# A change to a kernel

A Trainium2 kernel in raw Bass. Each change is traced through the code before it is run; then its result is given, and at the end why.

## The reference

~~~python
import numpy as np
import jax
import jax.numpy as jnp
def _softmax(x, axis=-1):
    return jax.nn.softmax(x, axis=axis)
def _gelu(x):
    return jax.nn.gelu(x, approximate=True)
def _silu(x):
    return jax.nn.silu(x)
def _sigmoid(x):
    return jax.nn.sigmoid(x)
def _layernorm(x, axis=-1, eps=1e-05):
    m = jnp.mean(x, axis=axis, keepdims=True)
    v = jnp.var(x, axis=axis, keepdims=True)
    return (x - m) / jnp.sqrt(v + eps)
def _scatter_add(tgt, idx, src, axis=0):
    return tgt.at[idx].add(src)
def _segment_sum(src, seg, n):
    return jax.ops.segment_sum(src, seg, n)
kernel_name = 'mk_gnn_preln_d2_gnn_r8_18cc71'
def setup_inputs(seed: int=0):
    np.random.seed(seed)
    _w = jnp.asarray
    def _rec_inputs():
        import jax
        import jax.numpy as jnp
        _gk = jax.random.key(seed)
        x = -0.0005121 + 1.001 * jax.random.normal(jax.random.fold_in(_gk, 1), (6250, 64), jnp.float32)
        _s = jax.random.randint(jax.random.fold_in(_gk, 2), (100000,), 0, 6250, jnp.int32)
        _d = jax.random.randint(jax.random.fold_in(_gk, 3), (100000,), 0, 6250, jnp.int32)
        _loop = jnp.arange(6250, dtype=jnp.int32)
        src = jnp.concatenate([_s, _d, _loop])
        dst = jnp.concatenate([_d, _s, _loop])
        _o = jnp.argsort(dst, stable=True)
        src = src[_o]
        dst = dst[_o]
        edge_attr_128 = -8.16379e-05 + 0.999858 * jax.random.normal(jax.random.fold_in(_gk, 12), (206250, 128), jnp.float32)
        edge_attr_64 = 0.000189758 + 1.00013 * jax.random.normal(jax.random.fold_in(_gk, 13), (206250, 64), jnp.float32)
        return (x, src, dst, edge_attr_128, edge_attr_64)
    x, src, dst, edge_attr_128, edge_attr_64 = _rec_inputs()
    def _L0_gnn_setup():
        import jax, jax.numpy as jnp
        import numpy as np
        N, E, RBF_DIM, DIM = (6250, 100000, 128, 64)
        BETA, THRESH = (0.5, 14.0)
        def softplus_b05(x):
            z = BETA * x
            safe = jnp.where(z > THRESH, 0.0, z)
            return jnp.where(z > THRESH, x, 1.0 / BETA * jnp.log1p(jnp.exp(safe)))
        key = jax.random.key(seed)
        ks = jax.random.split(key, 10)
        s = 0.02
        return {'new_node': jax.random.normal(ks[0], (N, DIM), jnp.float32), 'rbf': jax.random.normal(ks[1], (E, RBF_DIM), jnp.float32), 'edge_f': jax.random.normal(ks[2], (E, DIM), jnp.float32), 'src': jax.random.randint(ks[3], (E,), 0, N, jnp.int32), 'dst': jax.random.randint(ks[4], (E,), 0, N, jnp.int32), 'W1': jax.random.normal(ks[5], (RBF_DIM, DIM), jnp.float32) * s, 'b1': jnp.zeros((DIM,), jnp.float32), 'W2': jax.random.normal(ks[6], (DIM, DIM), jnp.float32) * s, 'b2': jnp.zeros((DIM,), jnp.float32), 'W3': jax.random.normal(ks[7], (DIM, DIM), jnp.float32) * s, 'b3': jnp.zeros((DIM,), jnp.float32)}
    _L0_gnn_all = _L0_gnn_setup()
    _L0_gnn_in = {k: v for k, v in _L0_gnn_all.items() if k in ('W1', 'b1', 'W2', 'b2', 'W3', 'b3')}
    del _L0_gnn_all
    def _L1_gnn_setup():
        import jax, jax.numpy as jnp
        import numpy as np
        N_NODES = 6250
        N_EDGES = 100000
        IN_C = 64
        key = jax.random.key(seed)
        ks = jax.random.split(key, 7)
        c2 = 2 * IN_C
        return {'features': jax.random.normal(ks[0], (N_NODES, IN_C), dtype=jnp.float32), 'W_lin': jax.random.normal(ks[1], (c2, c2), dtype=jnp.float32) / np.sqrt(c2), 'b_lin': jax.random.normal(ks[2], (c2,), dtype=jnp.float32) * 0.01, 'W_out': jax.random.normal(ks[3], (IN_C, c2), dtype=jnp.float32) / np.sqrt(c2), 'b_out': jax.random.normal(ks[4], (IN_C,), dtype=jnp.float32) * 0.01, 'src': jax.random.randint(ks[5], (N_EDGES,), 0, N_NODES, dtype=jnp.int32), 'dst': jax.random.randint(ks[6], (N_EDGES,), 0, N_NODES, dtype=jnp.int32)}
    _L1_gnn_all = _L1_gnn_setup()
    _L1_gnn_in = {k: v for k, v in _L1_gnn_all.items() if k in ('W_lin', 'b_lin', 'W_out', 'b_out')}
    del _L1_gnn_all
    return {'x': x, 'src': src, 'dst': dst, 'edge_attr_128': edge_attr_128, 'edge_attr_64': edge_attr_64, 'L0_gnn_W1': _L0_gnn_in['W1'], 'L0_gnn_b1': _L0_gnn_in['b1'], 'L0_gnn_W2': _L0_gnn_in['W2'], 'L0_gnn_b2': _L0_gnn_in['b2'], 'L0_gnn_W3': _L0_gnn_in['W3'], 'L0_gnn_b3': _L0_gnn_in['b3'], 'L1_gnn_W_lin': _L1_gnn_in['W_lin'], 'L1_gnn_b_lin': _L1_gnn_in['b_lin'], 'L1_gnn_W_out': _L1_gnn_in['W_out'], 'L1_gnn_b_out': _L1_gnn_in['b_out']}
def reference(x, src, dst, edge_attr_128, edge_attr_64, L0_gnn_W1, L0_gnn_b1, L0_gnn_W2, L0_gnn_b2, L0_gnn_W3, L0_gnn_b3, L1_gnn_W_lin, L1_gnn_b_lin, L1_gnn_W_out, L1_gnn_b_out):
    import jax
    import jax.numpy as jnp
    def _L0_gnn_ref(new_node, rbf, edge_f, src, dst, W1, b1, W2, b2, W3, b3):
        import jax, jax.numpy as jnp
        import numpy as np
        N, E, RBF_DIM, DIM = (6250, 100000, 128, 64)
        BETA, THRESH = (0.5, 14.0)
        def softplus_b05(x):
            z = BETA * x
            safe = jnp.where(z > THRESH, 0.0, z)
            return jnp.where(z > THRESH, x, 1.0 / BETA * jnp.log1p(jnp.exp(safe)))
        h = softplus_b05(rbf @ W1 + b1) @ W2 + b2
        edge_f_new = edge_f @ W3 + b3
        m = new_node[src] * h + edge_f_new
        out = jax.ops.segment_sum(m, dst, num_segments=N)
        return out
    def _L1_gnn_ref(features, W_lin, b_lin, W_out, b_out, src, dst):
        import jax, jax.numpy as jnp
        import numpy as np
        N_NODES = 6250
        N_EDGES = 100000
        IN_C = 64
        n_nodes = features.shape[0]
        ef = jnp.concatenate([features[src], features[dst]], axis=-1)
        att = jax.nn.relu(ef @ W_lin.T + b_lin)
        mx = jax.ops.segment_max(att, dst, num_segments=n_nodes)
        ex = jnp.exp(att - mx[dst])
        den = jax.ops.segment_sum(ex, dst, num_segments=n_nodes)
        alpha = ex / den[dst]
        new_features = jax.ops.segment_sum(alpha * ef, dst, num_segments=n_nodes)
        return new_features @ W_out.T + b_out
    h = jnp.maximum(_layernorm(x, axis=-1), 0.0)
    x = x + _L0_gnn_ref(h, edge_attr_128, edge_attr_64, src, dst, L0_gnn_W1, L0_gnn_b1, L0_gnn_W2, L0_gnn_b2, L0_gnn_W3, L0_gnn_b3)
    h = jnp.maximum(_layernorm(x, axis=-1), 0.0)
    x = x + _L1_gnn_ref(h, L1_gnn_W_lin, L1_gnn_b_lin, L1_gnn_W_out, L1_gnn_b_out, src, dst)
    return x
_drawn_inputs = setup_inputs
def setup_inputs(seed=0):
    import zlib
    import numpy as np
    out = dict(_drawn_inputs(seed))
    spreads = {'L0_gnn_b1': (0.0, 0.352), 'L0_gnn_b2': (0.0, 0.1), 'L0_gnn_b3': (0.0, 0.1)}
    factors = {'edge_attr_128': 3.826,
     'L0_gnn_W1': 3.846,
     'L1_gnn_W_lin': 48.051,
     'L1_gnn_b_lin': 64.0,
     'L1_gnn_b_out': 34.852}
    for name, (base, spread) in spreads.items():
        noise = np.random.default_rng([zlib.crc32(name.encode()), seed]).standard_normal(out[name].shape)
        drawn = base * np.exp(spread * noise) if base else spread * noise
        out[name] = jnp.asarray(drawn.astype(out[name].dtype))
    for name, factor in factors.items():
        out[name] = (out[name] * factor).astype(out[name].dtype)
    return out
~~~

## The kernel

This version passes the check below. Parts that the changes do not touch are left out, as marked.

~~~python
import concourse.bass as bass
from concourse import mybir
from contextlib import ExitStack
P = 128
NODES, EDGES = 6250, 206250
C = 64
RBF = 128
K = 26
CHUNKS = 62
T = K * CHUNKS
EDGES_PAD = P * T
NB = 49
NODES_PAD = P * NB
# ... lines 14 to 16 left out
ROW = 496
# ... lines 18 to 22 left out
LAG = 6
SECTIONS = [(0, 12), (12, 24), (24, 36), (36, 44), (44, NB)]
SETUP_SECTIONS = [(0, 20), (20, 40), (40, NB)]
# ... lines 26 to 35 stand in the diff
i32 = mybir.dt.int32
ALU = mybir.AluOpType
ACT = mybir.ActivationFunctionType
# ... lines 39 to 41 left out
class Chain:
    def __init__(self, eng, sem):
        self.eng, self.sem, self.n = eng, sem, 0
    def step(self, ins):
        self.n += 1
        ins.then_inc(self.sem, 1)
        return self.n
    def then_wait(self, ins):
        self.eng.wait_ge(self.sem, self.step(ins))
def ends_in(nc, ch, s, m, sel):
    for w in range(TURNS):
        ch.step(nc.vector.tensor_scalar(sel[:, w * WB:(w + 1) * WB, :], m.turn_node[:, :, :], float(w * WB), m.carried[:, 0:1],
                                        ALU.add, ALU.is_equal))
def quads_of(n, sections=SECTIONS):
    return [u for u, (b0, _) in enumerate(QUADS) if section_of(b0, sections) == n]
def size(j):
    return min(GROUP, K - j % GROUPS * GROUP)
def over_channels(ap, n=C):
    return ap.unsqueeze(1).to_broadcast([ap.shape[0], n, ap.shape[1]])
def over_last(ap, n=C):
    return ap.unsqueeze(2).to_broadcast([ap.shape[0], ap.shape[1], n])
def flat(ap):
    return ap.rearrange("p c t -> p (c t)")
def variance(nc, chain, act_asks, x, xc, sq, mean, var):
    chain.then_wait(nc.vector.tensor_reduce(mean, x, AX.X, ALU.add))
    chain.then_wait(nc.vector.tensor_scalar(mean, mean, 1.0 / C, None, ALU.mult))
    chain.then_wait(nc.vector.tensor_tensor(xc, x, over_last(mean), ALU.subtract))
    chain.then_wait(nc.vector.tensor_tensor(sq, xc, xc, ALU.mult))
    chain.then_wait(nc.vector.tensor_reduce(var, sq, AX.X, ALU.add))
    nc.vector.tensor_scalar(var, var, 1.0 / C, EPS, ALU.mult, ALU.add).then_inc(act_asks, 1)
# ... lines 72 to 75 left out
def setup_phase(nc, d, s, m):
    with ExitStack() as ctx:
        sb = lambda name, shape, dt=fp32: ctx.enter_context(nc.sbuf_tensor(name, shape, dt))
# ... lines 79 to 83 left out
        def _(sp):
            x_rows = d.x.rearrange("(p b) c -> p b c", b=NB)
            for n, (b0, b1) in enumerate(SETUP_SECTIONS):
# ... lines 87 to 94 left out
            for n, (b0, b1) in enumerate(SETUP_SECTIONS):
# ... lines 96 to 101 left out
            nc.gpsimd.iota(m.ident_i[:, :], [[1, P]], base=0, channel_multiplier=-1).then_inc(s.iota_ready, 1)
            nc.gpsimd.iota(m.early.turn_i[:, :, :], [[1, WB], [NB, P]], base=0, channel_multiplier=0).then_inc(s.iota_ready, 1)
            nc.gpsimd.iota(m.early.table_row_i[:, :], [[1, RC]], base=0, channel_multiplier=RC).then_inc(s.iota_ready, 1)
# ... lines 105 to 110 stand in the diff
            act.dma_start(m.b23_f[:, C:2 * C], d.b3.unsqueeze(0).to_broadcast([3, C])).then_inc(s.w_in, 16)
            def square(n):
                b0, b1 = SETUP_SECTIONS[n]
# ... lines 114 to 116 left out
            for n, (b0, b1) in enumerate(SETUP_SECTIONS):
# ... lines 118 to 122 left out
        def _(dve):
            ch = Chain(dve, s.setup_dve)
            nc.vector.memset(m.w23[:, :], 0.0).then_inc(s.w23_zero, 1)
            ch.step(nc.vector.memset(m.early.table_i[0:1, 0, :], 0))
            def centre(n):
# ... lines 128 to 130 left out
                ch.then_wait(nc.vector.tensor_reduce(mean, m.x[:, b0:b1, :], AX.X, ALU.add))
                ch.then_wait(nc.vector.tensor_scalar(mean, mean, 1.0 / C, None, ALU.mult))
                nc.vector.tensor_tensor(xc[:, b0:b1, :], m.x[:, b0:b1, :], over_last(mean), ALU.subtract).then_inc(s.xc1_ready, 1)
            def spread(n):
# ... lines 135 to 137 left out
                ch.then_wait(nc.vector.tensor_reduce(var, sq[:, b0:b1, :], AX.X, ALU.add))
                nc.vector.tensor_scalar(var, var, 1.0 / C, EPS, ALU.mult, ALU.add).then_inc(s.var1_ready, 1)
# ... lines 140 to 152 left out
    ch = Chain(dve, s.prepare_dve)
# ... lines 154 to 175 left out
    for part, r in ((m.b23_mid, 1), (m.b23_lo, 2)):
# ... lines 177 to 188 left out
    ch = Chain(dve, s.table_dve)
# ... lines 190 to 200 left out
def sum_phase(nc, d, s, m):
    with ExitStack() as ctx:
        sb = lambda name, shape, dt=fp32: ctx.enter_context(nc.sbuf_tensor(name, shape, dt))
        pb = lambda name, shape: ctx.enter_context(nc.psum_tensor(name, shape, fp32))
# ... lines 205 to 208 left out
        rows = sb("rows1", [P, K, C])
        g = [sb(f"h_src{q}", [P, K, C]) for q in range(2)]
        idx = [sb(f"idx1_{q}", [P, K], i32) for q in range(2)]
        mask = [sb(f"mask1_{q}", [P, C, K + 1]) for q in range(2)]
# ... lines 213 to 224 left out
        tail_ps, link_ps = turned[:, 0:P], turned[:, P:2 * P]
        carry_ps = pb("carry_ps", [P, BANK])[:, 0:C]
# ... lines 227 to 234 left out
        def _(sp):
# ... lines 236 to 245 left out
            def load_sources(i, q, first):
                if not first:
                    sp.wait_ge(s.gather1_in[q], 16 * K * i)
                sp.dma_start(idx[q][:, :], d.src_rows[:, bass.ds((i * 2 + q) * K, K)]).then_inc(s.idx1_in[q], 16)
            def store(k):
                sp.wait_ge(s.rows1_ready, k + 1)
                sp.dma_start(s1_rows[:, bass.ds(k * K, K), :], rows[:, :, :]).then_inc(s.rows1_stored, 16)
# ... lines 253 to 276 left out
        def _(pool):
            def gather(i, q, first, last=False):
                if not first:
                    pool.wait_ge(s.msg_ready, i * PAIR_G + (q - 1) * GROUPS)
                pool.wait_ge(s.idx1_in[q], 16 * (i + 1))
                pool.sem_inc(s.idx1_seen, 1)
                for t in range(K):
                    arrived = s.last_in[t // GROUP] if last else s.gather1_in[q]
                    nc.gpsimd.indirect_dma_start(g[q][:, t, :], None, d.h1_tab,
                                                 bass.IndirectOffsetOnAxis(idx[q][:, t:t + 1], 0)).then_inc(arrived, 16)
# ... lines 287 to 294 left out
        def _(pe):
# ... lines 296 to 318 left out
            def search(w, b, first):
# ... lines 320 to 323 left out
                for c in range(RC):
                    for part in (m.early.table_hi, m.early.table_lo):
                        last = nc.tensor.matmul(found[b % 2][:, 0:ROW + 1], below[:, c, b * P:(b + 1) * P], part[:, c, :],
# ... lines 327 to 512 left out
def node_phase(nc, d, s, m):
    with ExitStack() as ctx:
        sb = lambda name, shape, dt=fp32: ctx.enter_context(nc.sbuf_tensor(name, shape, dt))
        pb = lambda name, shape: ctx.enter_context(nc.psum_tensor(name, shape, fp32))
# ... lines 517 to 533 left out
        def _(pool):
            for n, (b0, b1) in enumerate(SECTIONS):
                for b in range(b0, b1):
                    nc.gpsimd.indirect_dma_start(agg[:, b, :], None, d.s1,
                                                 bass.IndirectOffsetOnAxis(m.last_i[:, b:b + 1], 0)).then_inc(s.agg_in[n], 16)
            for u, (b0, b1) in enumerate(QUADS):
                pool.wait_ge(s.ab_out, u + 1)
                for b in range(b0, b1):
                    nc.gpsimd.indirect_dma_start(d.v, bass.IndirectOffsetOnAxis(m.start_i[:, b:b + 1], 0), bd[:, b, :], None,
# ... lines 543 to 545 left out
        def _(sp):
# ... lines 547 to 549 left out
            sp.dma_start(wab[C:C + 1, C:2 * C], d.b_lin[0:C].unsqueeze(0)).then_inc(s.wab_in, 16)
            sp.dma_start(wo2[:, :], d.wout_t[C:2 * C, :]).then_inc(s.wab_in, 16)
            sp.dma_start(m.bo[:, :], d.b_out.unsqueeze(0).to_broadcast([P, C])).then_inc(s.bo_in, 16)
            for n, (b0, b1) in enumerate(SECTIONS):
# ... lines 554 to 561 stand in the diff
            def output_half(u):
                c0, c1 = QUADS[u]
                act.wait_ge(s.ho_ready, u + 1)
                for b in range(c0, c1):
                    last = nc.scalar.activation(ho[:, b, :], car[u % 2][:, (b - c0) * C:(b - c0 + 1) * C], ACT.Copy, scale=m.has[:, b:b + 1])
                last.then_inc(s.ho_out, 1)
            act.wait_ge(s.h2t_ones, 2)
            u = 0
            for n, (b0, b1) in enumerate(SECTIONS):
# ... lines 571 to 573 left out
                nc.scalar.copy(tab[:, b0:b1, C:2 * C], h2[:, b0:b1, :]).then_inc(s.tab_h2, 1)
                while u < len(QUADS) and QUADS[u][1] <= b1:
# ... lines 576 to 579 left out
                    nc.scalar.copy(h2t[u % 2][0:C, 0:w], turn[u % 2][:, 0:w]).then_inc(s.h2t_ready, 1)
# ... lines 581 to 586 left out
        def _(pe):
            pe.wait_ge(s.wab_in, 64)
            def turn_quad(u):
# ... lines 590 to 593 left out
                for b in range(b0, b1):
                    last = nc.tensor.transpose(turn[u % 2][:, (b - b0) * P:(b - b0 + 1) * P], h2[:, b, :], m.ident[:, :])
                last.then_inc(s.turned2, 1)
            def product(u):
# ... lines 598 to 604 left out
                for b in range(b0, b1):
                    at = (b - b0) * P
                    last = nc.tensor.matmul(ab[u % 2][:, at:at + P], h2t[u % 2][:, at:at + P], wab[:, :], start=True, stop=True)
                last.then_inc(s.ab_ready, 1)
                for b in range(b0, b1):
                    at = b - b0
                    last = nc.tensor.matmul(car[u % 2][:, at * C:(at + 1) * C], h2t[u % 2][0:C, at * P:(at + 1) * P], wo2[:, :],
                                            start=True, stop=True)
                last.then_inc(s.ho_ready, 1)
            def carried(u):
# ... lines 615 to 618 left out
                for b in range(b0, b1):
                    last = nc.tensor.matmul(ring[u % 4][:, (b - b0) * (C + 1):(b - b0 + 1) * (C + 1)], ends[:, b, :], m.carry1[:, :],
# ... lines 621 to 631 left out
        def _(dve):
# ... lines 633 to 636 left out
            def normalise(n):
                b0, b1 = SECTIONS[n]
                part = slice(b0, b1)
                dve.wait_ge(s.agg_in[n], 16 * (b1 - b0))
                ch.then_wait(nc.vector.tensor_tensor(agg[:, part, :], agg[:, part, :], over_last(m.has[:, part]), ALU.mult))
                ch.then_wait(nc.vector.tensor_tensor(m.x[:, part, :], m.x[:, part, :], agg[:, part, :], ALU.add))
                variance(nc, ch, s.var2_ready, m.x[:, part, :], xc[:, part, :], h2[:, part, :], stat[:, b0:b1], stat[:, NB + b0:NB + b1])
            def add_half(n):
                b0, b1 = SECTIONS[n]
                dve.wait_ge(s.ho_out, quads_of(n)[-1] + 1)
                ch.then_wait(nc.vector.tensor_tensor(m.x[:, b0:b1, :], m.x[:, b0:b1, :], ho[:, b0:b1, :], ALU.add))
# ... lines 648 to 657 left out
            dve.sem_inc(s.ends_ready, 1)
            for u, (b0, b1) in enumerate(QUADS):
                dve.wait_ge(s.car1_ready, u + 1)
                quad = ring[u % 4][:, 0:(b1 - b0) * (C + 1)].rearrange("p (b c) -> p b c", c=C + 1)
                ch.step(nc.vector.tensor_tensor(m.x[:, b0:b1, :], m.x[:, b0:b1, :], quad[:, :, 0:C], ALU.add))
                ch.step(nc.vector.tensor_scalar(m.keep[:, b0:b1], quad[:, :, C], -1.0, 1.0, ALU.mult, ALU.add))
                dve.wait_ge(s.node_dve, ch.n)
                dve.sem_inc(s.car1_used, 1)
            normalise(0)
            for n, (b0, b1) in enumerate(SECTIONS):
# ... lines 668 to 674 left out
            ch.step(nc.vector.tensor_tensor(m.keep2[:, :], m.keep[:, :], m.has[:, :], ALU.mult))
            dve.wait_ge(s.node_dve, ch.n)
def softmax_phase(nc, d, s, m):
# ... lines 678 to 702 stand in the diff
        mm, e_car = sb("mm", [P, C]), sb("e_car", [P, C])
        carry = sb("carry2", [P, 3, C])
# ... lines 705 to 769 stand in the diff
                    act.wait_ge(s.rows2_stored, 16 * k)
                nc.scalar.copy(rows[:, :, 0:C], den[:, :, 1:].rearrange("p c t -> p t c")).then_inc(s.den_copied, 1)
                nc.scalar.copy(rows[:, :, C:2 * C], num[:, :, 1:].rearrange("p c t -> p t c")).then_inc(s.num_copied, 1)
                act.wait_ge(s.den_copied, k + 1)
                act.wait_ge(s.num_copied, k + 1)
                act.sem_inc(s.rows2_ready, 1)
# ... lines 776 to 782 stand in the diff
            act.wait_ge(s.mask2_zero, 2)
            spread(0, 0, True)
            spread(1, 1, True)
            pair(0, True, False)
            with act.Fori(1, LASTP) as i:
                pair(i, False, False)
            pair(LASTP, False, True)
            def exp_of(ap, n):
                act.wait_ge(s.exp_asked, n)
                nc.scalar.activation(ap, ap, ACT.Exp).then_inc(s.exp_answered, 1)
# ... lines 793 to 796 left out
        @block.vector
        def _(dve):
# ... lines 799 to 810 stand in the diff
            dve.wait_ge(s.open_turned, 1)
            ch.step(nc.vector.tensor_copy(open_h2t[0:C, :], open_ps[0:C, 0:P]))
# ... lines 813 to 889 stand in the diff
            ch.then_wait(nc.vector.tensor_tensor_scan(open_t[:, 0, 1:], tl[:, 3, :], tl[:, 0, :], 0.0, ALU.mult, ALU.max))
            ch.then_wait(nc.vector.tensor_tensor(w_old[:, :], open_t[:, 0, 0:P], open_t[:, 0, 1:], ALU.subtract))
            nc.vector.tensor_scalar(w_old[:, :], w_old[:, :], 0.0, None, ALU.min).then_inc(s.exp_asked, 1)
            nc.vector.tensor_tensor(w_new[:, :], tl[:, 0, :], open_t[:, 0, 1:], ALU.subtract).then_inc(s.exp_asked, 1)
            dve.wait_ge(s.exp_answered, 2)
            ch.then_wait(nc.vector.tensor_tensor(w_old[:, :], w_old[:, :], tl[:, 3, :], ALU.mult))
            for r in (1, 2):
                ch.then_wait(nc.vector.tensor_tensor(tl[:, r, :], tl[:, r, :], w_new[:, :], ALU.mult))
                ins = nc.vector.tensor_tensor_scan(open_t[:, r, 1:], w_old[:, :], tl[:, r, :], 0.0, ALU.mult, ALU.add)
# ... lines 899 to 903 left out
            ch.then_wait(nc.vector.tensor_copy(carry[:, :, :], carry_ps[:, :, :]))
            ch.then_wait(nc.vector.tensor_tensor(mm[:, :], m.seg_m[:, :], carry[:, 0, :], ALU.max))
            nc.vector.tensor_tensor(m.fix[:, 0, :], m.seg_m[:, :], mm[:, :], ALU.subtract).then_inc(s.exp_asked, 1)
            nc.vector.tensor_tensor(e_car[:, :], carry[:, 0, :], mm[:, :], ALU.subtract).then_inc(s.exp_asked, 1)
            dve.wait_ge(s.exp_answered, 4)
            nc.vector.tensor_tensor(m.fix[:, 1:3, :], carry[:, 1:3, :], e_car[:, :].unsqueeze(1).to_broadcast([P, 2, C]),
                                    ALU.mult).then_inc(s.fix_ready, 1)
        @block.tensor
        def _(pe):
            pe.wait_ge(s.open_row_in, 16)
            nc.tensor.transpose(open_ps[0:C, 0:P], open_row[:, C:2 * C], m.ident[:, :]).then_inc(s.open_turned, 1)
# ... lines 915 to 920 stand in the diff
            nc.tensor.transpose(tail_ps[:, 3, :], m.link[:, 0:1].to_broadcast([P, C]), m.ident[:, :]).then_inc(s.tail2_turned, 1)
            pe.wait_ge(s.open2_ready, 1)
            for r in range(3):
                last = nc.tensor.transpose(carry_ps[:, r, :], open_t[:, r, 0:P], m.ident[0:C, 0:C])
            last.then_inc(s.carry2_turned, 1)
def end_phase(nc, d, s, m):
    with ExitStack() as ctx:
        sb = lambda name, shape, dt=fp32: ctx.enter_context(nc.sbuf_tensor(name, shape, dt))
        pb = lambda name, shape: ctx.enter_context(nc.psum_tensor(name, shape, fp32))
# ... lines 930 to 935 left out
        nft = [sb(f"nft{q}", [C, BANK]) for q in range(2)]
        turn = [pb(f"turn3_{q}", [P, BANK]) for q in range(2)]
        prod = [pb(f"prod{q}", [P, BANK]) for q in range(2)]
        car = [pb(f"car2_{q}", [P, BANK]) for q in range(4)]
# ... lines 940 to 949 left out
        def _(pool):
            for n, (b0, b1) in enumerate(END_SECTIONS):
                for b in range(b0, b1):
                    nc.gpsimd.indirect_dma_start(agg[:, b, :], None, d.s2,
                                                 bass.IndirectOffsetOnAxis(m.last_i[:, b:b + 1], 0)).then_inc(s.agg2_in[n], 16)
        @block.tensor
        def _(pe):
# ... lines 957 to 959 left out
            def carried(u):
# ... lines 961 to 963 left out
                for b in range(b0, b1):
                    last = nc.tensor.matmul(car[u % 4][:, (b - b0) * C:(b - b0 + 1) * C], ends[:, b, :], m.fix[:, 0, :], start=True, stop=True)
# ... lines 966 to 968 left out
                for b in range(b0, b1):
                    last = nc.tensor.matmul(turn[u % 2][:, (b - b0) * 2 * C:(b - b0 + 1) * 2 * C], ends[:, b, :],
                                            m.fix[:, 1:3, :].rearrange("p r c -> p (r c)"), start=True, stop=True)
                last.then_inc(s.addend_ready, 1)
            def turn_quad(u):
# ... lines 974 to 979 left out
                for b in range(b0, b1):
                    last = nc.tensor.transpose(turn[u % 2][0:C, (b - b0) * P:(b - b0 + 1) * P], nf[:, b, :], m.ident[:, :])
                last.then_inc(s.turned3, 1)
            def product(u):
# ... lines 984 to 987 left out
                for b in range(b0, b1):
                    last = nc.tensor.matmul(prod[u % 2][:, (b - b0) * C:(b - b0 + 1) * C],
# ... lines 990 to 1057 left out
class Semaphores:
    def __init__(self, sem):
# ... lines 1060 to 1073 left out
        self.first_masked = sem("first_masked")
# ... lines 1075 to 1131 left out
        self.vct_ready = sem("vct_ready")
        self.v_in = sem("v_in")
        self.mx_ready = sem("mx_ready")
        self.rows2_ready = sem("rows2_ready")
        self.rows2_stored = sem("rows2_stored")
        self.q_ready = sem("q_ready")
        self.w_ready = sem("w_ready")
        self.mask2_ready = sem("mask2_ready")
        self.b_ready = sem("b_ready")
        self.arg_ready = sem("arg_ready")
        self.step_ready = sem("step_ready")
        self.pw_ready = sem("pw_ready")
        self.wt_ready = sem("wt_ready")
# ... lines 1145 to 1149 left out
        self.b_carry = sem("b_carry")
        self.z2_ready = sem("z2_ready")
        self.m_carry = sem("m_carry")
        self.d_carry = sem("d_carry")
        self.n_carry = sem("n_carry")
# ... lines 1155 to 1165 left out
        self.exp_asked = sem("exp_asked")
        self.exp_answered = sem("exp_answered")
# ... lines 1168 to 1174 stand in the diff
        self.rows1_stored = sem("rows1_stored")
        self.step_raw = sem("step_raw")
        self.zeros_ready = sem("zeros_ready")
        self.rbf_in = [sem(f"rbf_in{q}") for q in range(2)]
        self.ef_in = [sem(f"ef_in{q}") for q in range(2)]
# ... lines 1180 to 1186 stand in the diff
        self.x_in = [sem(f"x_in{n}") for n in range(len(SETUP_SECTIONS))]
        self.agg_in = [sem(f"agg_in{n}") for n in range(len(SECTIONS))]
class Dram:
    def __init__(self, nc, x, src, dst_ext, dst_rows, rbf_t, ef_t, W1, b1, W2, b2, W3, b3, wlin_t, b_lin, wout_t, b_out, out):
        self.x = x
        self.src_rows = src.rearrange("(p t) -> p t", t=T)
# ... lines 1193 to 1211 left out
        self.tab2 = nc.dram_tensor("tab2", [NODES_PAD, 2 * C], fp32).ap()
        self.s2 = nc.dram_tensor("s2", [EDGES_PAD, 2 * C], fp32).ap()
class Resident:
    def __init__(self, sb):
        self.x = sb("x_sb", [P, NB, C])
        self.node_i = sb("node_i", [P, NB], i32)
        self.same = sb("same", [P, T])
        self.ident = sb("ident", [P, P])
        self.ident_i = sb("ident_i", [P, P], i32)
# ... lines 1221 to 1223 left out
        self.has = sb("has", [P, NB])
        self.tmp = sb("tmp", [P, NB])
        self.last_i = sb("last_i", [P, NB], i32)
        self.start_i = sb("start_i", [P, NB], i32)
        self.d0 = sb("d0", [P, 1])
        self.d0_i = sb("d0_i", [P, 1], i32)
        self.turn_node = sb("turn_node", [P, WB, P])
        self.first = sb("first", [P, T])
        self.carried = sb("carried", [P, 1])
        self.carry1 = sb("carry1", [P, C + 1])
# ... lines 1234 to 1240 stand in the diff
        self.tail2 = sb("tail2", [P, 3, C])
        self.w1h = sb("w1h", [RBF, C])
# ... lines 1243 to 1255 left out
class Early:
    def __init__(self, sb):
        self.dst_i = sb("dst_i", [P, T + 2], i32)
        self.dst_f = sb("dst_f", [P, T + 2])
        self.ends = sb("ends", [P, 1])
        self.table_i = sb("table_i", [RP, RC + 1, ROW], i32)
# ... lines 1262 to 1272 left out
        sb = lambda name, shape, dt=fp32: ctx.enter_context(nc.sbuf_tensor(name, shape, dt))
# ... lines 1274 to 1287 left out
    def padded(a, rows, fill=0):
# ... lines 1289 to 1293 left out
    before = np.concatenate([np.full((1,), -1, dst_pad.dtype), dst_pad[:-1]])
    after = np.concatenate([dst_pad[1:], np.full((1,), -1, dst_pad.dtype)])
# ... lines 1296 to 1314 left out
~~~

## The check

Each version is built for the chip and then run in the instruction-level simulator with its race detector on. The run must end, and the outputs must be finite and agree with the reference within bounds. A version can fail by a data race, a semaphore race, a deadlock, NaN or inf, wrong values, a read of memory that it has not written, or a refusal by the build. The simulator fills memory that was never written with NaN and refuses most reads of bytes that still belong to an earlier tile. The race detector takes semaphore waits and drains, with what follows from them, as order. Queue order serves between TensorE's matmuls and transposes, except in the row-tile case below; on another engine it does not order a compute instruction's write after an earlier compute instruction's read, whatever the distance. It also counts as data races, when nothing orders them, two engines on one PSUM bank and 32-partition quadrant, reads included; two matmuls from different row tiles of one tiling mode into one bank and quadrant; and two Pool instructions in which different Q7 cores both read or both write the same 16 partitions, the cores being counted from each operand's start partition. A wait on an engine's compute instruction covers its earlier compute instructions. Most reads of SBUF or PSUM bytes last written under another tensor's name are refused, padding included.

## Change 1, to the kernel above

~~~diff
--- before.py
+++ after.py
@@ -26,10 +26,15 @@
 END_SECTIONS = [(0, 8), (8, 16), (16, 24), (24, 32), (32, 40), (40, 44), (44, 48), (48, NB)]
 QUADS = [(b, min(b + 4, NB)) for b in range(0, NB, 4)]
 SKIP = EDGES_PAD + 1
+K2 = 31
+CHUNKS2 = T // K2
+BLOCKS = 4
+CB = C // BLOCKS
 EPS = 1e-5
 BANK = 512
 assert EDGES <= EDGES_PAD and NODES < NODES_PAD and RP * RC * ROW == EDGES_PAD
 assert 2 <= LAG < GROUPS
+assert K2 * CHUNKS2 == T and CHUNKS2 % 2 == 0 and CB * (K2 + 1) == BANK
 assert CHUNKS % 2 == 0 and ROW < BANK and TURNS * WB == NB and 2 * WB <= PAIR_G and TURNS + 1 < CHUNKS // 2 - 1
 fp32 = mybir.dt.float32
 bf16 = mybir.dt.bfloat16
@@ -105,6 +110,7 @@
         @block.scalar
         def _(act):
             act.dma_start(m.w1_raw[:, :], d.W1).then_inc(s.w_in, 16)
+            act.dma_start(m.sources[:, :], d.src_rows).then_inc(s.sources_in, 16)
             act.dma_start(m.w2_raw[:, :], d.W2).then_inc(s.w_in, 16)
             act.dma_start(m.b1_raw[:, :], d.b1.rearrange("(c o) -> c o", o=1)).then_inc(s.w_in, 16)
             act.dma_start(m.b23_f[:, 0:C], d.b2.unsqueeze(0).to_broadcast([3, C])).then_inc(s.w_in, 16)
@@ -554,8 +560,6 @@
                 sp.wait_ge(s.ab_out, [c0 < b1 <= c1 for c0, c1 in QUADS].index(True) + 1)
                 sp.wait_ge(s.tab_h2, n + 1)
                 sp.dma_start(d.tab2.rearrange("(p b) c -> p b c", b=NB)[:, b0:b1, :], tab[:, b0:b1, :]).then_inc(s.tab_stored, 16)
-            for q in range(2):
-                sp.dma_start(m.idx2[q][:, :], d.src_rows[:, q * K:(q + 1) * K]).then_inc(s.idx2_in[q], 16)
             sp.wait_ge(s.tab_stored, 16 * len(SECTIONS))
         @block.scalar
         def _(act):
@@ -678,25 +682,26 @@
     with ExitStack() as ctx:
         sb = lambda name, shape, dt=fp32: ctx.enter_context(nc.sbuf_tensor(name, shape, dt))
         pb = lambda name, shape: ctx.enter_context(nc.psum_tensor(name, shape, fp32))
-        g = [sb(f"ah_src{q}", [P, K, 2 * C]) for q in range(2)]
-        idx = m.idx2
-        vin = sb("vin", [P, K, C])
-        rows = sb("rows2", [P, K, 2 * C])
-        unit = lambda name: sb(name, [P, C, K + 1])
+        K1 = K2 + 1
+        g = [sb(f"ah_src{q}", [P, K2, 2 * C]) for q in range(2)]
+        vin = sb("vin", [P, K2, C])
+        rows = sb("rows2", [P, K2, 2 * C])
+        unit = lambda name: sb(name, [P, C, K1])
         mask = [unit(f"mask2_{q}") for q in range(2)]
-        vct = [unit(f"vct{q}") for q in range(2)]
-        bexp, zb = unit("bexp"), unit("zb")
-        mx = [unit(f"mx{q}") for q in range(2)]
-        pw = [unit(f"pw{q}") for q in range(2)]
-        wt = [unit(f"wt{q}") for q in range(2)]
-        qs, den, num = unit("qs"), unit("den"), unit("num")
-        fm, fm_max = sb("fm", [P, C, K]), sb("fm_max", [P, C])
+        b_run = [unit(f"b_run{q}") for q in range(2)]
+        mx, pw, qs, den, num = unit("mx"), unit("pw"), unit("qs"), unit("den"), unit("num")
+        fm, fm_max = sb("fm", [P, C, K2]), sb("fm_max", [P, C])
+        zb_ps = pb("zb_ps", [P, C * K1])
+        wt_ps = pb("wt_ps", [P, C * K1])
+        zb = zb_ps[:, :].rearrange("p (c t) -> p c t", t=K1)
+        wt = wt_ps[:, :].rearrange("p (c t) -> p c t", t=K1)
+        blocks = [slice(n * CB, (n + 1) * CB) for n in range(BLOCKS)]
         open_row = sb("open_row", [P, 2 * C])
         open_h2t = sb("open_h2t", [C + 1, P])
         wb = sb("wb", [C + 1, C])
-        open_ps = pb("open_ps", [P, BANK])
-        tail_ps = pb("tail2_ps", [C, 4, P])
-        carry_ps = pb("carry2_ps", [P, BANK])[:, 0:3 * C].rearrange("p (r c) -> p r c", c=C)
+        open_ps = wt_ps[:, 0:BANK]
+        tail_ps = zb_ps[0:C, 0:BANK].rearrange("p (r n) -> p r n", n=P)
+        carry_ps = zb_ps[:, BANK:BANK + 3 * C].rearrange("p (r c) -> p r c", c=C)
         tl = sb("tl", [C, 4, P])
         open_t = sb("open2_t", [C, 3, P + 1])
         w_old, w_new = sb("w_old", [C, P]), sb("w_new", [C, P])
@@ -705,65 +710,54 @@
         block = ctx.enter_context(nc.Block())
         s2_rows = d.s2.rearrange("(p t) c -> p t c", t=T)
         v_rows = d.v.rearrange("(p t) c -> p t c", t=T)
-        LASTP = CHUNKS // 2 - 1
+        LASTP = CHUNKS2 // 2 - 1
         @block.sync
         def _(sp):
-            def load_sources(i, q):
-                sp.wait_ge(s.gather2_in[q], 16 * K * i)
-                sp.dma_start(idx[q][:, :], d.src_rows[:, bass.ds((i * 2 + q) * K, K)]).then_inc(s.idx2_in[q], 16)
-            def load_b(k, first):
-                if not first:
+            def load_b(k):
+                if k:
                     sp.wait_ge(s.vct_ready, k)
-                sp.dma_start(vin[:, :, :], v_rows[:, bass.ds(k * K, K), :]).then_inc(s.v_in, 16)
+                sp.dma_start(vin[:, :, :], v_rows[:, k * K2:(k + 1) * K2, :]).then_inc(s.v_in, 16)
             def store(k):
                 sp.wait_ge(s.rows2_ready, k + 1)
-                sp.dma_start(s2_rows[:, bass.ds(k * K, K), :], rows[:, :, :]).then_inc(s.rows2_stored, 16)
+                sp.dma_start(s2_rows[:, k * K2:(k + 1) * K2, :], rows[:, :, :]).then_inc(s.rows2_stored, 16)
             sp.dma_start(wb[0:C, :], d.wlin_t[C:2 * C, 0:C]).then_inc(s.wb_in, 16)
             sp.dma_start(wb[C:C + 1, :], d.b_lin[0:C].unsqueeze(0)).then_inc(s.wb_in, 16)
-            load_b(0, True)
-            load_b(1, False)
-            with sp.Fori(0, LASTP) as i:
-                for q in range(2):
-                    load_sources(i + 1, q)
-                    load_b(i * 2 + q + 2, False)
-                    store(i * 2 + q)
-            store(CHUNKS - 2)
-            store(CHUNKS - 1)
-            sp.wait_ge(s.rows2_stored, 16 * CHUNKS)
+            load_b(0)
+            load_b(1)
+            for k in range(CHUNKS2):
+                if k + 2 < CHUNKS2:
+                    load_b(k + 2)
+                store(k)
+            sp.wait_ge(s.rows2_stored, 16 * CHUNKS2)
         @block.gpsimd
         def _(pool):
-            def gather(i, q, first):
-                if not first:
-                    pool.wait_ge(s.q_ready, i * 2 + q - 1)
-                pool.wait_ge(s.idx2_in[q], 16 * (i + 1))
-                pool.sem_inc(s.idx2_seen, 1)
-                for t in range(K):
-                    nc.gpsimd.indirect_dma_start(g[q][:, t, :], None, d.tab2,
-                                                 bass.IndirectOffsetOnAxis(idx[q][:, t:t + 1], 0)).then_inc(s.gather2_in[q], 16)
             nc.gpsimd.indirect_dma_start(open_row[:, :], None, d.tab2,
                                          bass.IndirectOffsetOnAxis(m.d0_i[:, 0:1], 0)).then_inc(s.open_row_in, 16)
-            gather(0, 0, True)
-            gather(0, 1, True)
-            with pool.Fori(1, CHUNKS // 2) as i:
-                gather(i, 0, False)
-                gather(i, 1, False)
+            pool.wait_ge(s.sources_in, 16)
+            for k in range(CHUNKS2):
+                if k >= 2:
+                    pool.wait_ge(s.q_ready, BLOCKS * (k - 1))
+                for t in range(K2):
+                    nc.gpsimd.indirect_dma_start(g[k % 2][:, t, :], None, d.tab2,
+                                                 bass.IndirectOffsetOnAxis(m.sources[:, k * K2 + t:k * K2 + t + 1], 0)).then_inc(s.gather2_in[k % 2], 16)
         @block.scalar
         def _(act):
             def spread(k, q, first):
                 if not first:
-                    act.wait_ge(s.w_ready, k - 1)
-                nc.scalar.copy(mask[q][:, :, 1:], over_channels(m.same[:, bass.ds(k * K, K)])).then_inc(s.mask2_ready, 1)
+                    act.wait_ge(s.mx_ready, k - 1)
+                nc.scalar.copy(mask[q][:, :, 1:], over_channels(m.same[:, bass.ds(k * K2, K2)])).then_inc(s.mask2_ready, 1)
                 act.wait_ge(s.v_in, 16 * (k + 1))
                 if not first:
-                    act.wait_ge(s.b_ready, k - 1)
-                nc.scalar.copy(vct[q][:, :, 1:], vin[:, :, :].rearrange("p t c -> p c t")).then_inc(s.vct_ready, 1)
-            def weights(k, q):
+                    act.wait_ge(s.z2_ready, k - 1)
+                    act.wait_ge(s.b_carry, k)
+                nc.scalar.copy(b_run[q][:, :, 1:], vin[:, :, :].rearrange("p t c -> p c t")).then_inc(s.vct_ready, 1)
+            def weights(k):
                 act.wait_ge(s.step_raw, k + 1)
-                nc.scalar.activation(wt[q][:, :, 1:], wt[q][:, :, 1:], ACT.Relu).then_inc(s.step_ready, 1)
+                nc.scalar.activation(wt[:, :, 1:], wt[:, :, 1:], ACT.Relu).then_inc(s.step_ready, 1)
                 act.wait_ge(s.arg_ready, k + 1)
-                nc.scalar.activation(pw[q][:, :, 1:], pw[q][:, :, 1:], ACT.Exp).then_inc(s.pw_ready, 1)
+                nc.scalar.activation(pw[:, :, 1:], pw[:, :, 1:], ACT.Exp).then_inc(s.pw_ready, 1)
                 act.wait_ge(s.step_ready, k + 1)
-                nc.scalar.activation(wt[q][:, :, 1:], wt[q][:, :, 1:], ACT.Exp, scale=-1.0).then_inc(s.wt_ready, 1)
+                nc.scalar.activation(wt[:, :, 1:], wt[:, :, 1:], ACT.Exp, scale=-1.0).then_inc(s.wt_ready, 1)
             def to_rows(k, first):
                 act.wait_ge(s.sums_ready, 2 * (k + 1))
                 if not first:
@@ -776,7 +770,7 @@
             def pair(i, first, last):
                 for q in range(2):
                     k = i * 2 + q
-                    weights(k, q)
+                    weights(k)
                     if not last:
                         spread(k + 2, q, False)
                     to_rows(k, first and q == 0)
@@ -799,12 +793,10 @@
             ch = Chain(dve, s.soft_dve)
             nc.vector.memset(mask[0][:, :, 0:1], 0.0).then_inc(s.mask2_zero, 1)
             nc.vector.memset(mask[1][:, :, 0:1], 0.0).then_inc(s.mask2_zero, 1)
-            ch.step(nc.vector.memset(mx[1][:, :, K:K + 1], 0.0))
+            ch.step(nc.vector.memset(mx[:, :, K2:K1], 0.0))
             ch.step(nc.vector.memset(m.seg_m[:, :], 0.0))
-            ch.step(nc.vector.memset(den[:, :, K:K + 1], 0.0))
-            ch.step(nc.vector.memset(num[:, :, K:K + 1], 0.0))
-            ch.step(nc.vector.memset(wt[0][:, :, 0:1], 0.0))
-            ch.step(nc.vector.memset(wt[1][:, :, 0:1], 0.0))
+            ch.step(nc.vector.memset(den[:, :, K2:K1], 0.0))
+            ch.step(nc.vector.memset(num[:, :, K2:K1], 0.0))
             ch.step(nc.vector.memset(open_h2t[C:C + 1, :], 1.0))
             dve.wait_ge(s.bo_in, 16)
             ch.step(nc.vector.tensor_tensor(m.x[:, :, :], m.x[:, :, :], m.bo[:, :].unsqueeze(1).to_broadcast([P, NB, C]), ALU.add))
@@ -813,77 +805,78 @@
             dve.wait_ge(s.soft_dve, ch.n)
             dve.sem_inc(s.open_h2t_ready, 1)
             dve.wait_ge(s.b_open_ready, 1)
-            ch.then_wait(nc.vector.tensor_copy(bexp[:, :, K], open_ps[:, P:P + C]))
-            def scale_step(k, q):
-                dve.wait_ge(s.wt_ready, k + 1)
-                nc.vector.tensor_tensor(wt[q][:, :, 1:], wt[q][:, :, 1:], mask[q][:, :, 1:], ALU.mult).then_inc(s.w_ready, 1)
-            def spread_b(k, q):
+            nc.vector.tensor_copy(b_run[0][:, :, 0:1], open_ps[:, P:P + C].unsqueeze(2)).then_inc(s.b_carry, 1)
+            dve.wait_ge(s.b_carry, 1)
+            ch.then_wait(nc.vector.memset(wt[:, :, 0:1], 0.0))
+            def spread_b(k, q, first):
                 dve.wait_ge(s.vct_ready, k + 1)
                 dve.wait_ge(s.mask2_ready, k + 1)
-                nc.vector.tensor_copy(vct[q][:, :, 0:1], bexp[:, :, K:K + 1]).then_inc(s.b_carry, 1)
-                dve.wait_ge(s.b_carry, k + 1)
-                nc.vector.tensor_tensor_scan(flat(bexp[:, :, :]), flat(mask[q][:, :, :]), flat(vct[q][:, :, :]), 0.0,
-                                             ALU.mult, ALU.add).then_inc(s.b_ready, 1)
-            def attention(i, q, first):
-                k = i * 2 + q
-                dve.wait_ge(s.gather2_in[q], 16 * K * (i + 1))
-                dve.wait_ge(s.b_ready, k + 1)
-                nc.vector.tensor_tensor(zb[:, :, 1:], g[q][:, :, 0:C].rearrange("p t c -> p c t"), bexp[:, :, 1:],
-                                        ALU.add).then_inc(s.z2_ready, 1)
-                nc.vector.tensor_copy(zb[:, :, 0:1], mx[1 - q][:, :, K:K + 1]).then_inc(s.m_carry, 1)
+                if not first:
+                    nc.vector.tensor_copy(b_run[q][:, :, 0:1], b_run[1 - q][:, :, K2:K1]).then_inc(s.b_carry, 1)
+                    dve.wait_ge(s.b_carry, k + 1)
+                for part in blocks:
+                    nc.vector.tensor_tensor_scan(flat(b_run[q][:, part, :]), flat(mask[q][:, part, :]), flat(b_run[q][:, part, :]), 0.0,
+                                                 ALU.mult, ALU.add).then_inc(s.b_ready, 1)
+            def attention(k, q):
                 dve.wait_ge(s.z2_ready, k + 1)
+                nc.vector.tensor_copy(zb[:, :, 0:1], mx[:, :, K2:K1]).then_inc(s.m_carry, 1)
                 dve.wait_ge(s.m_carry, k + 1)
-                nc.vector.tensor_tensor_scan(flat(mx[q][:, :, :]), flat(mask[q][:, :, :]), flat(zb[:, :, :]), 0.0,
+                nc.vector.tensor_tensor_scan(flat(mx[:, :, :]), flat(mask[q][:, :, :]), zb_ps[:, :], 0.0,
                                              ALU.mult, ALU.max).then_inc(s.mx_ready, 1)
                 dve.wait_ge(s.mx_ready, k + 1)
-                nc.vector.tensor_tensor(wt[q][:, :, 1:], mx[q][:, :, 1:], mx[q][:, :, 0:K], ALU.subtract).then_inc(s.step_raw, 1)
-                nc.vector.scalar_tensor_tensor(pw[q][:, :, 1:], zb[:, :, 1:], 0.0, mx[q][:, :, 1:], ALU.max, ALU.subtract).then_inc(s.arg_ready, 1)
-            def first_max(k, q):
-                nc.vector.tensor_tensor(fm[:, :, :], mx[q][:, :, 1:], over_channels(m.first[:, bass.ds(k * K, K)]), ALU.mult).then_inc(s.first_masked, 1)
-                dve.wait_ge(s.first_masked, k + 1)
+                nc.vector.tensor_tensor(wt[:, :, 1:], zb[:, :, 1:], mx[:, :, 0:K2], ALU.subtract).then_inc(s.step_raw, 1)
+                nc.vector.scalar_tensor_tensor(pw[:, :, 1:], zb[:, :, 1:], 0.0, mx[:, :, 1:], ALU.max, ALU.subtract).then_inc(s.arg_ready, 1)
+            def first_max(k):
+                for part in (slice(0, C // 2), slice(C // 2, C)):
+                    nc.vector.tensor_tensor(fm[:, part, :], mx[:, part, 1:], over_channels(m.first[:, bass.ds(k * K2, K2)], C // 2),
+                                            ALU.mult).then_inc(s.first_masked, 1)
+                dve.wait_ge(s.first_masked, 2 * (k + 1))
                 nc.vector.tensor_reduce(fm_max[:, :], fm[:, :, :], AX.X, ALU.max).then_inc(s.first_reduced, 1)
                 dve.wait_ge(s.first_reduced, k + 1)
                 nc.vector.tensor_tensor(m.seg_m[:, :], m.seg_m[:, :], fm_max[:, :], ALU.max).then_inc(s.first_kept, 1)
                 dve.wait_ge(s.first_kept, k + 1)
             def weighted(k, q):
                 dve.wait_ge(s.pw_ready, k + 1)
-                nc.vector.tensor_tensor(qs[:, :, 1:], pw[q][:, :, 1:], g[q][:, :, C:2 * C].rearrange("p t c -> p c t"),
-                                        ALU.mult).then_inc(s.q_ready, 1)
-                nc.vector.tensor_copy(pw[q][:, :, 0:1], den[:, :, K:K + 1]).then_inc(s.d_carry, 1)
-                nc.vector.tensor_copy(qs[:, :, 0:1], num[:, :, K:K + 1]).then_inc(s.n_carry, 1)
-            def sums(k, q, first):
+                for part in blocks:
+                    nc.vector.tensor_tensor(qs[:, part, 1:], pw[:, part, 1:],
+                                            g[q][:, :, C + part.start:C + part.stop].rearrange("p t c -> p c t"), ALU.mult).then_inc(s.q_ready, 1)
+                nc.vector.tensor_copy(pw[:, :, 0:1], den[:, :, K2:K1]).then_inc(s.d_carry, 1)
+                nc.vector.tensor_copy(qs[:, :, 0:1], num[:, :, K2:K1]).then_inc(s.n_carry, 1)
+            def scale_step(k):
+                dve.wait_ge(s.wt_ready, k + 1)
+                nc.vector.tensor_tensor(wt[:, :, 1:], wt[:, :, 1:], over_channels(m.same[:, bass.ds(k * K2, K2)]), ALU.mult).then_inc(s.w_ready, 1)
+            def sums(k, first):
                 dve.wait_ge(s.d_carry, k + 1)
                 dve.wait_ge(s.w_ready, k + 1)
                 if not first:
                     dve.wait_ge(s.rows2_ready, k)
-                nc.vector.tensor_tensor_scan(flat(den[:, :, :]), flat(wt[q][:, :, :]), flat(pw[q][:, :, :]), 0.0,
+                nc.vector.tensor_tensor_scan(flat(den[:, :, :]), wt_ps[:, :], flat(pw[:, :, :]), 0.0,
                                              ALU.mult, ALU.add).then_inc(s.sums_ready, 1)
-                dve.wait_ge(s.q_ready, k + 1)
+                dve.wait_ge(s.q_ready, BLOCKS * (k + 1))
                 dve.wait_ge(s.n_carry, k + 1)
-                nc.vector.tensor_tensor_scan(flat(num[:, :, :]), flat(wt[q][:, :, :]), flat(qs[:, :, :]), 0.0,
+                nc.vector.tensor_tensor_scan(flat(num[:, :, :]), wt_ps[:, :], flat(qs[:, :, :]), 0.0,
                                              ALU.mult, ALU.add).then_inc(s.sums_ready, 1)
                 dve.wait_ge(s.sums_ready, 2 * (k + 1))
             def pair(i, first, last):
                 for q in range(2):
                     k = i * 2 + q
-                    attention(i, q, first)
+                    attention(k, q)
                     if not (last and q == 1):
-                        spread_b(k + 1, 1 - q)
+                        spread_b(k + 1, 1 - q, False)
+                        first_max(k)
                     weighted(k, q)
-                    scale_step(k, q)
-                    sums(k, q, first and q == 0)
-                    if not (last and q == 1):
-                        first_max(k, q)
-            spread_b(0, 0)
+                    scale_step(k)
+                    sums(k, first and q == 0)
+            spread_b(0, 0, True)
             pair(0, True, False)
             with dve.Fori(1, LASTP) as i:
                 pair(i, False, False)
             pair(LASTP, False, True)
-            for r, part in enumerate((mx[1], den, num)):
-                ch.step(nc.vector.tensor_copy(m.tail2[:, r, :], part[:, :, K]))
+            for r, part in enumerate((mx, den, num)):
+                ch.step(nc.vector.tensor_copy(m.tail2[:, r, :], part[:, :, K2]))
             dve.wait_ge(s.soft_dve, ch.n)
             dve.sem_inc(s.tail2_ready, 1)
-            first_max(CHUNKS - 1, 1)
+            first_max(CHUNKS2 - 1)
             dve.wait_ge(s.tail2_turned, 1)
             ch.then_wait(nc.vector.tensor_copy(tl[:, :, :], tail_ps[:, :, :]))
             ch.then_wait(nc.vector.memset(open_t[:, :, :], 0.0))
@@ -915,6 +908,22 @@
             pe.wait_ge(s.wb_in, 32)
             pe.wait_ge(s.open_h2t_ready, 1)
             nc.tensor.matmul(open_ps[:, P:P + C], open_h2t[:, :], wb[:, :], start=True, stop=True).then_inc(s.b_open_ready, 1)
+            def logits(k, i, q, first):
+                pe.wait_ge(s.b_ready, BLOCKS * (k + 1))
+                pe.wait_ge(s.gather2_in[q], 16 * K2 * (i + 1))
+                if not first:
+                    pe.wait_ge(s.step_raw, k)
+                    pe.wait_ge(s.arg_ready, k)
+                for part in blocks:
+                    nc.tensor.matmul(zb[:, part, 1:], m.ident[:, :], b_run[q][:, part, 1:], start=True, stop=False)
+                    last = nc.tensor.matmul(zb[:, part, 1:], m.ident[:, :],
+                                            g[q][:, :, part].rearrange("p t c -> p c t"), start=False, stop=True)
+                last.then_inc(s.z2_ready, 1)
+            logits(0, 0, 0, True)
+            logits(1, 0, 1, False)
+            with pe.Fori(1, CHUNKS2 // 2) as i:
+                logits(i * 2, i, 0, False)
+                logits(i * 2 + 1, i, 1, False)
             pe.wait_ge(s.tail2_ready, 1)
             for r in range(3):
                 nc.tensor.transpose(tail_ps[:, r, :], m.tail2[:, r, :], m.ident[:, :])
@@ -1168,7 +1177,7 @@
         self.end_dve = sem("end_dve")
         self.w23_zero = sem("w23_zero")
         self.idx1_seen = sem("idx1_seen")
-        self.idx2_seen = sem("idx2_seen")
+        self.sources_in = sem("sources_in")
         self.iota_ready = sem("iota_ready")
         self.prepare_dve = sem("prepare_dve")
         self.prepared = sem("prepared")
@@ -1180,7 +1189,6 @@
         self.gather1_in = [sem(f"gather1_in{q}") for q in range(2)]
         self.gather2_in = [sem(f"gather2_in{q}") for q in range(2)]
         self.idx1_in = [sem(f"idx1_in{q}") for q in range(2)]
-        self.idx2_in = [sem(f"idx2_in{q}") for q in range(2)]
         self.found_ready = [sem(f"found_ready{q}") for q in range(2)]
         self.last_in = [sem(f"last_in{j}") for j in range(GROUPS)]
         self.agg2_in = [sem(f"agg2_in{n}") for n in range(len(END_SECTIONS))]
@@ -1234,7 +1242,7 @@
         self.keep = sb("keep", [P, NB])
         self.keep2 = sb("keep2", [P, NB])
         self.seg_m = sb("seg_m", [P, C])
-        self.idx2 = [sb(f"idx2_{q}", [P, K], i32) for q in range(2)]
+        self.sources = sb("sources", [P, T], i32)
         self.bo = sb("bo", [P, C])
         self.fix = sb("fix", [P, 3, C])
         self.link = sb("link", [P, 1])
~~~

### Trace

1. Hunks in diff order.
- Constants: K2=31, CHUNKS2=52, BLOCKS=4, CB=16, with an assert.
- Setup, scalar queue: new DMA into `m.sources`, semaphore `sources_in`.
- Node phase, sync queue: both `m.idx2` loads removed.
- Softmax buffers: units become [P,64,32]; `b_run` replaces `vct`/`bexp`; `mx` and `pw` become single; `zb` and `wt` move to PSUM; `open_ps`, `tail_ps`, `carry_ps` become views of them.
- Sync: static loop, no index loads. Pool: static gathers indexed from `m.sources`.
- Scalar: `spread` guards change; `weights` works on PSUM.
- Vector: scans in blocks, new step formula, `first_max` moved and halved.
- Tensor: new `logits`.
- Semaphores and Resident: `idx2*` out, `sources` in.

2. Constants. T = 26*62 = 1612 = 31*52; 52 is even; 16*32 = 512 = BANK. The asserts hold. LASTP = 25, so pairs run 0, 1..24, 25 and cover chunks 0..51. The last slice ends at 51*31+31 = 1612.

3. Does memory fit? `zb_ps` and `wt_ps` are 2048 fp32 each, 8 KiB or 4 banks; together 16 KiB, all eight banks, with no other PSUM tensor printed in the phase. SBUF in softmax before: 26624+6656+13312+15*6912+6656 = 156928 B. After: 31744+7936+15872+9*8192+7936 = 137216 B. The resident growth is 6448-208 = 6240 B, so softmax shrinks. The other phases grow by 6240 B; the sum phase's allocations are partly left out, so that total cannot be formed and remains a risk.

4. `m.sources`: who writes it before pool reads? The setup DMA increments `sources_in` by 16; `pool.wait_ge(s.sources_in, 16)` precedes every softmax gather that uses it. The Trainium skill says the full 16 means all data landed. One DMA feeds that semaphore. Order closed.

5. `logits` legality. `zb[:, part, 1:]` is 16 x 31 = 496 columns with step 32, inside bank n for block n. The moving operands `b_run[q][:, part, 1:]` and `g[q][:, :, part].rearrange("p t c -> p c t")` are both [P,16,31] fp32 in SBUF, as is the stationary `m.ident`. `start=True` clears that bank's bits and writes 496 columns; `start=False` adds on the same columns. Column 0 is untouched by either, and clearing bits leaves data. The identity sums b and a, as the old vector add did. A NaN in one partition would now spread to all, but the old elementwise sum fed the outputs too, and the gathered table and v supply finite values as far as printed.

6. `zb` overwrite. logits(k) waits `step_raw >= k` and `arg_ready >= k`: the last readers of chunk k-1. For k=1 this is 1 and 1. The `m_carry` copy and the mx scan are earlier vector instructions and were waited on. Vector touches `zb` for k only after `z2_ready >= k+1`. Between `arg_ready` and that wait, vector runs `spread_b`, `first_max`, `weighted`, `scale_step` and `sums`, on SBUF or the `wt` banks. No tensor/vector bank overlap.

7. `wt` banks. Vector writes step, then scalar does Relu and Exp after `step_raw`; vector returns at `wt_ready >= k+1`. In between vector works on `zb` and SBUF. Tensor does not write `wt` after the opening matmul, which `b_open_ready` closes. The opening copy reads `open_ps[:, P:P+C]`, then `dve.wait_ge(s.b_carry, 1)` stands before the memset of column 0. The next step write follows `sums`, which waits `sums_ready >= 2(k+1)`, covering both scans of `wt_ps`.

8. One PSUM input per vector instruction? The mx scan has mask in SBUF and `zb_ps` in PSUM; the step has `zb` and SBUF `mx`; `pw` has `zb` and `mx`; the sums have `wt_ps` and SBUF `pw` or `qs`. Always one, so the rule that a second PSUM input reads as zeros is not met. Writes to PSUM are fp32. All SBUF inputs start at partition 0.

9. Step formula. The old value was mx[t]-mx[t-1]; the new one is zb[t]-mx[t-1] followed by Relu. Where same=1, mx[t]=max(mx[t-1],zb[t]), so the relu equals the old difference. Where same=0, `scale_step` multiplies by 0; exp(-relu) is at most 1, so finite. Column 0 of `mx` is max(0, carry) = carry, since the carry starts at 0 and never falls below it. Equal.

10. `b_run` hazards. Trip k=2: scalar's spread(2) overwrites `b_run[0]` 1: after `z2_ready >= 1` (logits 0 done, hence `b_ready >= 4`) and `b_carry >= 2`. The opening copy gives 1 and spread_b(1)'s copy of `b_run[0]` column 31 gives 2, so the last reader is done. Vector's own carry copy for k reads scans of k-1: attention(k-1) waited `z2_ready >= k`, which followed `b_ready >= 4k`. The in-place scan reads and writes element by element at one position; column 0 has mask 0, so it yields the carry and the blocks are independent.

11. Mask reuse: spread(k) waits `mx_ready >= k-1`, i.e. the mx scan of k-2, and the b scans of k-2 precede that. `scale_step` no longer reads the mask, but `m.same`. Closed.

12. Single `mx`, `pw`, `fm`. The mx scan of k follows `z2_ready >= k+1`, itself after `step_raw` and `arg_ready >= k`; `first_max(k-1)` waited `first_masked >= 2k` through `first_kept`. `pw` is rewritten after `q_ready` 4k and `sums_ready` 2k were waited. `fm` is rewritten after `first_reduced`. The count ends at 2*52 = 104.

13. Gathers. Chunk k>=2 waits `q_ready >= 4(k-1)`, so all four blocks of k-2; tensor's read of the same buffer ended before vector's. For k=2: 4. `weighted` reads `g` after `z2_ready`, which followed `gather2_in[q] >= 496(i+1)`. No second round is in flight when that wait is met.

14. Deadlock? Scalar: weights(k), spread(k+2) needing `b_carry >= k+2`, given by spread_b(k+1), which vector runs right after attention(k) and which needs only `vct_ready` and `mask2_ready` k+2 from the previous scalar trip. Sync: load_b(2) needs `vct_ready` 2, met before pair 0; load_b(3) follows store(0), and scalar does to_rows(0) before spread(3). Last: no load above 51, no spread after 51. It drains.

15. End views. `tail_ps` (bank 0) and `carry_ps` (bank 1) reuse `zb` after `tail2_ready`, which follows a wait on `soft_dve`, covering vector's earlier `zb` reads. `first_max` then uses SBUF only. Same tensor name, so no stale-name read.

16. Weighing. No fault was found in the ordering, values or operand rules. The riskiest new access is tensor's rewriting of single-buffered `zb`, closed by `pe.wait_ge(s.arg_ready, k)`. What stays open is 6240 B of resident growth in the sum phase. The forecast is a pass.

Verdict before the run: it passes the check (chance of passing: 80 in 100).

### Result

The version passed the check. It also gave the right result on a Trainium2 chip.

## Why change 1 passed

A near version produced NaN or inf:

~~~text
NonfiniteError: dt.float32@wt_ps_set+1:[[2048, 128], [32, 64], [1, 31]]_acted has 669 nonfinite elements, 0.26343560987903225%
~~~

From that version to this one:

~~~diff
--- before.py
+++ after.py
@@ -754,7 +754,9 @@
             def weights(k):
                 act.wait_ge(s.step_raw, k + 1)
-                nc.scalar.activation(wt[:, :, 1:], wt[:, :, 1:], ACT.Exp, scale=-1.0).then_inc(s.wt_ready, 1)
+                nc.scalar.activation(wt[:, :, 1:], wt[:, :, 1:], ACT.Relu).then_inc(s.step_ready, 1)
                 act.wait_ge(s.arg_ready, k + 1)
                 nc.scalar.activation(pw[:, :, 1:], pw[:, :, 1:], ACT.Exp).then_inc(s.pw_ready, 1)
+                act.wait_ge(s.step_ready, k + 1)
+                nc.scalar.activation(wt[:, :, 1:], wt[:, :, 1:], ACT.Exp, scale=-1.0).then_inc(s.wt_ready, 1)
             def to_rows(k, first):
                 act.wait_ge(s.sums_ready, 2 * (k + 1))
@@ -843,6 +845,5 @@
             def scale_step(k):
                 dve.wait_ge(s.wt_ready, k + 1)
-                nc.vector.scalar_tensor_tensor(wt[:, :, 1:], wt[:, :, 1:], 1.0, over_channels(m.same[:, bass.ds(k * K2, K2)]),
-                                               ALU.min, ALU.mult).then_inc(s.w_ready, 1)
+                nc.vector.tensor_tensor(wt[:, :, 1:], wt[:, :, 1:], over_channels(m.same[:, bass.ds(k * K2, K2)]), ALU.mult).then_inc(s.w_ready, 1)
             def sums(k, first):
                 dve.wait_ge(s.d_carry, k + 1)
~~~

The fragile place is the new step formula. `wt[:, :, 1:]` used to hold `mx[t]-mx[t-1]`, which a running maximum keeps non-negative within a segment. It now holds `zb[:, :, 1:]` minus `mx[:, :, 0:K2]`, which is far below zero wherever a logit lies well under the running maximum or a new segment follows one with a large maximum. `nc.scalar.activation(wt[:, :, 1:], wt[:, :, 1:], ACT.Relu)` clamps it first, so `ACT.Exp` with `scale=-1.0` stays at or below 1. `act.wait_ge(s.step_ready, k + 1)` orders the two activations.

The near version exponentiates the raw difference. Its message names the `wt_ps` view at offset 1 with 128 x 64 x 31 = 253952 elements, exactly `wt[:, :, 1:]`, and "_acted"; 669 of them is the printed 0.2634 percent. Overflow to inf is the likely kind; the message says only nonfinite. Its later `ALU.min` with 1.0 comes after the activation, so it cannot prevent an inf being written on the way. In arithmetic that min would turn +inf into 1, so harm on a chip does not follow; not run.

The rule is from the code and the message: the activation's own output must be finite, not only the masked result. Inputs scaled by `'L1_gnn_W_lin': 48.051` likely make the differences large.

The trace in hindsight. The forecast was right. Step 9 decided it: it derived that Relu equals the old difference inside a segment and that the exponential is at most 1, which is what the near version lost. Recounts agree: 156928 and 137216 bytes, 6240 bytes of resident growth, 496 per gather round, 104 for `first_masked`. Step 16 names the `zb` rewrite as riskiest; the near run shows the exponent to be another place to break. Step 3's unformed sum-phase total and step 5's "as far as printed" rested on left-out lines; the pass settles the space and shows finite values on this run.

To carry over. When a softmax rewrite takes a difference against an earlier running maximum, check the sign of every element entering `ACT.Exp`, masked ones included, and that the clamp comes before the exponential and not after it.
